# Graph-attention block followed by a two-expert mixture feed-forward layer

A Trainium2 kernel in raw Bass, and a series of changes to it. Each change is traced through the code, then its result is given.

The kernel handles 64 graphs of 128 nodes in 32 pairs, and each engine runs its own program in one block. In the first phase `pipeline` drives 36 skewed steps: the sync queue loads `xin` and `adjin` into four-slot rings, the tensor, scalar and vector engines compute attention, residual and gate, and Pool scatters each finished row of `rows` into the DRAM buffer `slots`, grouped by pair of experts. In the second phase `tiles` and `tiles_skewed` drive 91 tiles of 128 rows: the sync queue loads them, two experts chosen through `desc` are applied, and Pool scatters the results to the output rows. Each driver has a Python prologue, a `Fori` loop whose body is four steps, and a Python tail. Counting semaphores, one per product and, for the DMAs of a ring, one per ring slot, order every writer against its readers and every reuse of a slot.

## The inputs

The reference program's inputs, by name, type and shape:

~~~text
x: float32 [64, 128, 128]
adj: float32 [64, 128, 128]
L0_gnn_W_lin: float32 [128, 128]
L0_gnn_b_lin: float32 [128]
L0_gnn_W_q: float32 [128, 128]
L0_gnn_W_k: float32 [128, 128]
L0_gnn_ln_g: float32 [128]
L0_gnn_ln_b: float32 [128]
L0_ffn_gate_w: float32 [128, 8]
L0_ffn_gate_b: float32 [8]
L0_ffn_W1: float32 [8, 128, 256]
L0_ffn_b1: float32 [8, 256]
L0_ffn_W2: float32 [8, 256, 128]
L0_ffn_b2: float32 [8, 128]
~~~

## The kernel

This version passes the check below. Parts that the changes do not touch are left out, as marked.

~~~python
import concourse.bass as bass
from concourse import mybir
from contextlib import ExitStack
def graph_block_kernel(
    nc: bass.Bass,
    x: bass.AP,
    adj: bass.AP,
    w_lin: bass.AP,
    b_lin: bass.AP,
    w_q: bass.AP,
    w_k: bass.AP,
    ln_g: bass.AP,
    ln_b: bass.AP,
    gate_w: bass.AP,
    gate_b: bass.AP,
    w1: bass.AP,
    b1: bass.AP,
    w2: bass.AP,
    b2: bass.AP,
    out: bass.AP,
):
    f32 = mybir.dt.float32
# ... lines 23 to 26 left out
    ALU = mybir.AluOpType
    ACT = mybir.ActivationFunctionType
    AX = mybir.AxisListType
    ds = bass.ds
    P = 128
    GRAPHS, N, D = x.shape
    E = gate_w.shape[1]
    HID = w1.shape[2]
    H = 4
    HD = D // H
    SCALE = float(HD) ** -0.5
    LEAK = 0.01
    EPS = 1e-5
    TINY = 1.2e-38
    G = 2
    PAIRS = GRAPHS // G
    GD = G * D
    GH = G * H
    NODES = GRAPHS * N
    NP = E * (E - 1) // 2
    REGION = NODES + P
    DUMMY_ROW = NP * REGION
    TILES = (NODES + NP * (P - 1)) // P
    KC = HID // P
    ROW = D + 8
    C_WA, C_WB, C_MEAN, C_RSTD, C_NODE = D, D + 1, D + 2, D + 3, D + 4
    NO_NODE = 1 << 20
# ... lines 54 to 56 left out
    slots = nc.dram_tensor("slots", (DUMMY_ROW + P, ROW), f32).ap()
    ctx = ExitStack()
    with ctx:
        def sb(name, shape, dt=f32):
            return ctx.enter_context(nc.sbuf_tensor(name, shape, dt))
        def pb(name, shape, dt=f32):
            return ctx.enter_context(nc.psum_tensor(name, shape, dt))
        def sem(name):
            return ctx.enter_context(nc.semaphore(name))
# ... lines 66 to 88 left out
        b2_bc = sb("b2_bc", [P, E * D])
        filler = sb("filler", [P, ROW])
        xin = sb("xin", [P, 4, G, D])
        adjin = sb("adjin", [P, 4, G, N])
# ... lines 93 to 120 left out
        xb = sb("xb", [P, 2, G, D])
        rows = sb("rows", [P, 4, G, ROW])
        st3 = sb("st3", [P, 2, G, 6])
        mv3 = sb("mv3", [P, 2, G, 2])
# ... lines 125 to 158 left out
        tilesf = sb("tilesf", [P, NP])
        zero28 = sb("zero28", [P, NP])
        cum = sb("cum", [P, NP])
        past = sb("past", [P, NP])
        scr28 = sb("scr28", [P, NP])
        ge7 = sb("ge7", [P, E - 1])
        scr7 = sb("scr7", [P, E - 1])
        tinfo = sb("tinfo", [P, 8])
        padrow = sb("padrow", [P, NP], i32)
        desc = sb("desc", [1, 3 * P], i32)
        R2 = 4
        rin = sb("rin", [P, R2, ROW])
        rid = sb("rid", [P, R2], u32)
        nx = sb("nx", [P, R2, D])
        xh = sb("xh", [D, R2, P], f32r)
        xo = sb("xo", [D, R2, P], f32r)
        hb = sb("hb", [P, R2, 2 * HID])
        hg = sb("hg", [P, R2, 2 * HID])
        hT = sb("hT", [P, R2, 2 * KC, P])
        ra = sb("ra", [P, R2, D])
        rb = sb("rb", [P, R2, D])
        rc = sb("rc", [P, R2, D])
        ro = sb("ro", [P, R2, D])
        bank = [pb(f"bank{i}", [P, 512]) for i in range(8)]
        pS = [bank[0], bank[1]]
        pE = [bank[2], bank[3]]
        pQK = bank[4]
        pX = bank[5]
        pYT = bank[6]
        pY = bank[7]
        s_const = sem("s_const")
        s_iota_c = sem("s_iota_c")
        s_chain = sem("s_chain")
        s_passed = {e: sem(f"s_passed_{n}") for n, e in (("dve", nc.vector.engine), ("pool", nc.gpsimd.engine))}
        s_iota = sem("s_iota")
        s_par = sem("s_par")
        s_w1 = sem("s_w1")
        s_w1hi = sem("s_w1hi")
        s_w1lo = sem("s_w1lo")
        s_x = [sem(f"s_x{r}") for r in range(4)]
        s_adj = [sem(f"s_adj{r}") for r in range(4)]
        names = ("st1 mv1 ve1 rs1 nrm nTp nrmT qk Xp qkc qkl qT xlb xl S att adjh degc degm degp dis "
                 "Ep adjhT xs YTp yT Yp yv st2 mv2 ve2 rs2 yn yg xb res st3 mv3 ve3 rs3 n3 n3Tp n3T "
                 "Lp lg mx ix zz sp sn rn ez es er w12 ixf ea eb tb pid sel dw sdw sw wa row "
                 "oh seen seen1 rank slott pos base slot").split()
        S = {n: sem("p_" + n) for n in names}
        s_scat = [sem(f"s_scat{r}") for r in range(4)]
        names2 = "nx T1 xh xo L1 hb hg Tg hT L2 ra rb rc ro rid".split()
        Q = {n: sem("q_" + n) for n in names2}
        q_in = [sem(f"q_in{r}") for r in range(R2)]
        q_out = [sem(f"q_out{r}") for r in range(R2)]
        s_cnt = sem("s_cnt")
        s_plan = sem("s_plan")
        s_tin = sem("s_tin")
        s_descp = sem("s_descp")
        s_desc = sem("s_desc")
        s_pad = sem("s_pad")
        block = ctx.enter_context(nc.Block())
        def reached(eng, s, v):
            if isinstance(v, int) and v <= 0:
                return
            eng.wait_ge(s, v)
        def reached_alone(eng, s, v):
            if isinstance(v, int):
                return reached(eng, s, v)
            eng.wait_ge(s, v)
            eng.sem_inc(s_passed[eng.engine], 1)
        STEPS = PAIRS + 4
        FIRST, BODY = 8, 4
        LOOPED = (PAIRS - 1 - FIRST) // BODY * BODY
        def pipeline(eng, step):
            for i in range(FIRST):
                step(i, i)
            with eng.Fori(0, LOOPED // BODY) as turn:
                for k in range(BODY):
                    step(turn * BODY + (FIRST + k), FIRST + k)
            for i in range(FIRST + LOOPED, STEPS):
                step(i, i)
        def live(k, lag):
            return 0 <= k - lag < PAIRS
        WEIGHTS_AT, HI_AT, LO_AT = 2, 6, 7
        T_FIRST = 8
        T_LOOPED = (TILES - T_FIRST) // R2 * R2
        def tiles(eng, step):
            for t in range(T_FIRST):
                step(t, t)
            with eng.Fori(0, T_LOOPED // R2) as turn:
                for k in range(R2):
                    step(turn * R2 + (T_FIRST + k), T_FIRST + k)
            for t in range(T_FIRST + T_LOOPED, TILES):
                step(t, t)
        def ring_count(i, k, per):
            q = k % 4
            if isinstance(i, int):
                return per * ((i - q) // 4 + 1)
            return (i - q) * (per // 4) + per
        def tiles_skewed(eng, step):
            for t in range(T_FIRST):
                step(t, t)
            with eng.Fori(0, T_LOOPED // R2 - 1) as turn:
                for k in range(R2):
                    step(turn * R2 + (T_FIRST + k), T_FIRST + k)
            for t in range(T_FIRST + T_LOOPED - R2, TILES + 2):
                step(t, t)
        @block.sync
        def _(sp_):
            for dst, src in ((wq_sb, w_q), (wk_sb, w_k), (wlin_sb, w_lin), (gatew_sb, gate_w)):
                sp_.dma_start(dst[:, :], src).then_inc(s_par, 16)
            for dst, src in ((blin_bc, b_lin), (lng_bc, ln_g), (lnb_bc, ln_b), (gateb_bc, gate_b)):
                sp_.dma_start(dst[:, :], src.partition_broadcast(P)).then_inc(s_par, 16)
            def step(i, k):
                if isinstance(i, int) and i == WEIGHTS_AT:
                    sp_.dma_start(w1_sb[:, :].rearrange("p (e h) -> p e h", e=E), w1.rearrange("e p h -> p e h")).then_inc(s_w1, 16)
                    sp_.dma_start(w2_sb[:, :, :], w2.rearrange("e (c p) d -> p (e c) d", p=P)).then_inc(s_w1, 16)
                    sp_.dma_start(b1_bc[:, :], b1.rearrange("e h -> (e h)").partition_broadcast(P)).then_inc(s_w1, 16)
                    sp_.dma_start(b2_bc[:, :], b2.rearrange("e d -> (e d)").partition_broadcast(P)).then_inc(s_w1, 16)
                if k + 2 >= PAIRS:
                    return
                r = (k + 2) % 4
                reached(sp_, S["xb"], (i - 1) if k - 1 > 0 else 0)
                reached(sp_, S["adjh"], (i - 1) if k - 1 > 0 else 0)
                sp_.dma_start(xin[:, r, :, :], x_t[:, ds((i + 2) * G, G), :]).then_inc(s_x[r], 16)
                sp_.dma_start(adjin[:, r, :, :], adj_t[:, ds((i + 2) * G, G), :]).then_inc(s_adj[r], 16)
            for p in range(2):
                sp_.dma_start(xin[:, p, :, :], x_t[:, p * G:(p + 1) * G, :]).then_inc(s_x[p], 16)
                sp_.dma_start(adjin[:, p, :, :], adj_t[:, p * G:(p + 1) * G, :]).then_inc(s_adj[p], 16)
            pipeline(sp_, step)
            sp_.wait_ge(s_plan, 1)
            for p in range(NP):
                row = sp_.value_load(padrow[0:1, p:p + 1], min_val=0, max_val=DUMMY_ROW)
                sp_.dma_start(slots[ds(row, P), :], filler[:, :]).then_inc(s_pad, 16)
            sp_.dma_start(slots[DUMMY_ROW:DUMMY_ROW + P, :], filler[:, :]).then_inc(s_pad, 16)
            sp_.wait_ge(s_pad, 16 * (NP + 1))
            for r in range(4):
                sp_.wait_ge(s_scat[r], 16 * G * (PAIRS // 4))
            sp_.wait_ge(s_desc, 1)
            def load_tile(t, k):
                r = k % R2
                reached(sp_, Q["ro"], (t - R2 + 1) if k >= R2 else 0)
                row = sp_.value_load(desc[0:1, ds(t, 1)], min_val=0, max_val=DUMMY_ROW)
                sp_.dma_start(rin[:, r, :], slots[ds(row, P), :]).then_inc(q_in[r], 16)
            tiles(sp_, load_tile)
        @block.tensor
        def _(pe):
            mm = nc.tensor.matmul
            pe.wait_ge(s_const, 1)
            pe.wait_ge(s_iota, 1)
            pe.wait_ge(s_par, 16 * 8)
            def norm_T(i, k):
                b = k % 2
                reached(pe, S["nrm"], i + 1)
                reached(pe, S["qkc"], i)
                for g in range(G):
                    last = nc.tensor.transpose(pQK[:, g * N:(g + 1) * N], nrm[:, b, g, :], ident[:, :])
                last.then_inc(S["nTp"], 1)
            def step(i, k):
                if k == 0:
                    norm_T(0, 0)
                if live(k, 0):
                    b = k % 2
                    reached(pe, S["nrmT"], i + 1)
                    mm(pQK[:, 0:GD], wq_sb[:, :], nrmT[:, b, :, :].rearrange("p g n -> p (g n)"), start=True, stop=True)
                    mm(pQK[:, GD:2 * GD], wk_sb[:, :], nrmT[:, b, :, :].rearrange("p g n -> p (g n)"), start=True, stop=True).then_inc(S["qk"], 1)
                    if k >= 1:
                        reached(pe, S["xlb"], i)
                    if live(k, 3):
                        reached(pe, S["n3T"], i - 2)
                    for g in range(G):
                        last = mm(pX[:, g * D:(g + 1) * D], nrmT[:, b, g, :], wlin_sb[:, :], start=True, stop=True)
                    last.then_inc(S["Xp"], 1)
                if live(k, 1):
                    b = (k - 1) % 2
                    reached(pe, S["adjh"], i)
                    if k >= 2:
# ... lines 333 to 366 left out
                        for h in range(H):
                            last = mm(pYT[h * HD:(h + 1) * HD, g * N:(g + 1) * N], xs[:, b, g, h * HD:(h + 1) * HD],
                                      adjhT[:, b, g, h, :], start=True, stop=True, skip_group_check=True)
                    last.then_inc(S["YTp"], 1)
                if live(k + 1, 0):
                    norm_T(i + 1, k + 1)
                if live(k, 2):
                    b = (k - 2) % 2
                    reached(pe, S["n3"], i - 1)
                    if live(k, 0):
                        reached(pe, S["xlb"], i + 1)
                    for g in range(G):
                        last = nc.tensor.transpose(pX[:, g * N:(g + 1) * N], n3[:, b, g, :], ident[:, :])
                    last.then_inc(S["n3Tp"], 1)
                if live(k, 1):
                    b = (k - 1) % 2
                    reached(pe, S["yT"], i)
                    if k >= 2:
                        reached(pe, S["yv"], i - 1)
                    if live(k, 3):
                        reached(pe, S["slott"], i - 2)
                    for g in range(G):
                        last = nc.tensor.transpose(pY[:, g * D:(g + 1) * D], yT[:, b, g, :], ident[:, :])
                    last.then_inc(S["Yp"], 1)
                if live(k, 2):
                    b = (k - 2) % 2
                    reached(pe, S["n3T"], i - 1)
                    if live(k, 1):
                        reached(pe, S["yT"], i)
                    if live(k, 3):
                        reached(pe, S["lg"], i - 2)
                    for g in range(G):
                        last = mm(pYT[:, g * E:(g + 1) * E], n3T[:, b, g, :], gatew_sb[:, :], start=True, stop=True)
                    last.then_inc(S["Lp"], 1)
            pipeline(pe, step)
            pe.wait_ge(S["slott"], PAIRS)
            pe.wait_ge(S["seen"], PAIRS)
            pe.wait_ge(S["lg"], PAIRS)
            mm(bank[7][:, 0:NP], ones[:, :], seen[:, PAIRS % 4, :], start=True, stop=True).then_inc(s_cnt, 1)
            pe.wait_ge(s_tin, 1)
            for j in range(3):
                last = mm(bank[7][0:1, 128 + j * P:128 + (j + 1) * P], tinfo[:, j:j + 1], ident[:, :], start=True, stop=True)
            last.then_inc(s_descp, 1)
            pe.wait_ge(s_desc, 1)
            pe.wait_ge(s_w1, 16 * 4)
            pe.wait_ge(s_w1lo, 1)
            pe.wait_ge(s_w1hi, 1)
            def first_T(t, k):
                reached(pe, Q["nx"], t + 1)
                if k >= 2:
                    reached(pe, Q["xo"], t - 1)
                nc.tensor.transpose(bank[k % 2][:, 0:P], nx[:, k % R2, :], ident[:, :]).then_inc(Q["T1"], 1)
            def step2(t, k):
                if k == 0:
                    first_T(0, 0)
                if k < TILES:
                    r = k % R2
                    ea_ = pe.value_load(desc[0:1, ds(P + t, 1)], min_val=0, max_val=E - 1)
                    eb_ = pe.value_load(desc[0:1, ds(2 * P + t, 1)], min_val=0, max_val=E - 1)
                    reached(pe, Q["xo"], t + 1)
                    if k >= 2:
                        reached(pe, Q["hb"], t - 1)
                    o = bank[2 + k % 2]
                    for j, e in enumerate((ea_, eb_)):
                        oj = o[:, j * HID:(j + 1) * HID]
                        hi = w1_hi[:, ds(e * HID, HID)]
                        lo = w1_lo[:, ds(e * HID, HID)]
                        mm(oj, xo[:, r, :], hi, start=True, stop=False)
                        mm(oj, xh[:, r, :], lo, start=False, stop=False)
                        last = mm(oj, xh[:, r, :], hi, start=False, stop=True)
                    last.then_inc(Q["L1"], 1)
                if 1 <= k <= TILES:
                    r = (k - 1) % R2
                    reached(pe, Q["hg"], t)
                    if k >= 3:
                        reached(pe, Q["hT"], t - 2)
                    o = bank[4 + (k - 1) % 2]
                    for c in range(2 * KC):
                        last = nc.tensor.transpose(o[:, c * P:(c + 1) * P], hg[:, r, c * P:(c + 1) * P], ident[:, :])
                    last.then_inc(Q["Tg"], 1)
                if k + 1 < TILES:
                    first_T(t + 1, k + 1)
                if k >= 2:
                    r = (k - 2) % R2
                    ea_ = pe.value_load(desc[0:1, ds(P + t - 2, 1)], min_val=0, max_val=E - 1)
                    eb_ = pe.value_load(desc[0:1, ds(2 * P + t - 2, 1)], min_val=0, max_val=E - 1)
                    reached(pe, Q["hT"], t - 1)
                    if k >= 4:
                        reached(pe, Q["ro"], t - 3)
                    o = bank[6 + (k - 2) % 2]
                    w2f = w2_sb[:, :, :].rearrange("p c d -> p (c d)")
                    for j, e in enumerate((ea_, eb_)):
                        for c in range(KC):
                            last = mm(o[:, j * D:(j + 1) * D], hT[:, r, j * KC + c, :],
                                      w2f[:, ds(e * (KC * D) + c * D, D)], start=(c == 0), stop=(c == KC - 1))
                    last.then_inc(Q["L2"], 1)
            tiles_skewed(pe, step2)
        @block.scalar
        def _(act):
            fn = nc.scalar.activation
            def evac_norm(i, k):
                b = k % 2
                reached(act, S["nTp"], i + 1)
                if k >= 2:
                    reached(act, S["Xp"], i - 1)
                fn(nrmT[:, b, :, :], pQK[:, 0:GD].rearrange("p (g n) -> p g n", g=G), ACT.Copy).then_inc(S["nrmT"], 1)
            def step(i, k):
                if k == 0:
                    evac_norm(0, 0)
                if isinstance(i, int) and i == HI_AT:
                    act.wait_ge(s_w1, 16 * 4)
                    fn(w1_hi[:, :], w1_sb[:, :], ACT.Copy).then_inc(s_w1hi, 1)
                if live(k, 0):
                    b = k % 2
                    reached(act, S["qk"], i + 1)
                    if k >= 2:
                        reached(act, S["qkl"], i - 1)
                    fn(qkc[:, b, :, :, :].rearrange("p a g n -> p (a g n)"), pQK[:, :], ACT.Copy).then_inc(S["qkc"], 1)
                if live(k, 1):
                    b = (k - 1) % 2
                    reached(act, S["Ep"], i)
                    if k >= 3:
                        reached(act, S["YTp"], i - 2)
                    for g in range(G):
                        last = fn(adjhT[:, b, g, :, :], pE[g][:, :].rearrange("p (h n) -> p h n", h=H), ACT.Copy)
                    last.then_inc(S["adjhT"], 1)
                if live(k, 0):
                    b = k % 2
                    reached(act, S["qkl"], i + 1)
                    if k >= 2:
                        reached(act, S["S"], i - 1)
                    for h in range(H):
                        rng = slice(h * HD, (h + 1) * HD)
                        last = fn(qbd[rng, b, :, h, :], qkl[rng, b, 0, :, :], ACT.Copy)
                    last.then_inc(S["qT"], 1)
                    reached(act, S["S"], i + 1)
                    if k >= 2:
                        reached(act, S["adjh"], i - 1)
                    for g in range(G):
                        last = fn(att[:, b, g, :, :], pS[g][:, :].rearrange("p (h n) -> p h n", h=H), ACT.Sigmoid, scale=SCALE)
                    last.then_inc(S["att"], 1)
                if live(k, 1):
                    b = (k - 1) % 2
                    reached(act, S["YTp"], i)
                    if k >= 3:
                        reached(act, S["Yp"], i - 2)
                    fn(yT[:, b, :, :], pYT[:, 0:GD].rearrange("p (g n) -> p g n", g=G), ACT.Copy).then_inc(S["yT"], 1)
                if live(k + 1, 0):
                    evac_norm(i + 1, k + 1)
                if live(k, 2):
                    b = (k - 2) % 2
                    reached(act, S["n3Tp"], i - 1)
                    if k >= 4:
                        reached(act, S["Lp"], i - 3)
                    fn(n3T[:, b, :, :], pX[:, 0:GD].rearrange("p (g n) -> p g n", g=G), ACT.Copy).then_inc(S["n3T"], 1)
                if live(k, 3):
                    b = (k - 3) % 2
                    reached(act, S["zz"], i - 2)
                    if k >= 5:
                        reached(act, S["ez"], i - 4)
                    fn(sp[:, b, :, :], zz[:, b, :, :], ACT.Sigmoid).then_inc(S["sp"], 1)
                    fn(sn[:, b, :, :], zz[:, b, :, :], ACT.Sigmoid, scale=-1.0).then_inc(S["sn"], 1)
            act.wait_ge(s_const, 1)
            pipeline(act, step)
            def step2(t, k):
                if k < TILES:
                    r = k % R2
                    reached(act, Q["T1"], t + 1)
                    if k >= R2:
                        reached(act, Q["L1"], t - R2 + 1)
                    fn(xh[:, r, :], bank[k % 2][:, 0:P], ACT.Copy).then_inc(Q["xh"], 1)
                if k >= 1 and k - 1 < TILES:
                    r = (k - 1) % R2
                    reached(act, Q["hb"], t)
                    if k - 1 >= R2:
                        reached(act, Q["Tg"], t - R2)
                    fn(hg[:, r, :], hb[:, r, :], ACT.Gelu).then_inc(Q["hg"], 1)
                    reached(act, Q["Tg"], t)
                    if k - 1 >= R2:
                        reached(act, Q["L2"], t - R2)
                    fn(hT[:, r, :, :], bank[4 + (k - 1) % 2][:, :].rearrange("p (c n) -> p c n", c=2 * KC), ACT.Copy).then_inc(Q["hT"], 1)
            tiles_skewed(act, step2)
        @block.gpsimd
        def _(pool):
            gp = nc.gpsimd
            gp.memset(ident[:, :], 0.0).then_inc(s_iota_c, 1)
            gp.memset(before[:, :], 1.0)
            gp.memset(ones[:, :], 1.0)
            gp.memset(neg_half[:, :], -0.5)
            gp.memset(filler[:, :], 0.0)
            gp.memset(eps_t[:, :], EPS)
            gp.memset(rows[:, :, :, D:ROW], 0.0)
            gp.memset(seen[:, 0, :], 0.0)
            gp.memset(zero28[:, :], 0.0).then_inc(s_iota_c, 1)
            pool.wait_ge(s_iota_c, 2)
            gp.affine_select(out=ident[:, :], in_=ident[:, :], compare_op=ALU.not_equal, fill=1.0, base=0,
                             pattern=[[-1, P]], channel_multiplier=1)
            gp.affine_select(out=before[:, :], in_=before[:, :], compare_op=ALU.is_gt, fill=0.0, base=0,
                             pattern=[[1, P]], channel_multiplier=-1)
            gp.iota(pair_no[:, :], [[1, NP]], base=0, channel_multiplier=0, allow_small_or_imprecise_dtypes=True)
            gp.iota(node_no[:, :], [[N, GRAPHS]], base=0, channel_multiplier=1)
            gp.iota(part_no[:, :], [[1, 1]], base=0, channel_multiplier=1, allow_small_or_imprecise_dtypes=True)
            for b in range(1, E):
                gp.memset(tri[:, b - 1:b], float(b * (b - 1) // 2))
            gp.memset(filler[:, C_NODE:C_NODE + 1].bitcast(i32), NO_NODE).then_inc(s_iota, 1)
            def var_rstd(src, vtmp, dst, sem_in, sem_v, sem_out, i, k, lag, readers):
                b = (k - lag) % 2
                reached(pool, S[sem_in], i + 1 - lag)
                if k - lag >= 2:
                    reached(pool, S[readers], i - 1 - lag)
                gp.tensor_tensor(vtmp[:, b, :], src[:, b, :, 1], eps_t[:, :], ALU.add).then_inc(S[sem_v], 1)
                reached(pool, S[sem_v], i + 1 - lag)
                gp.tensor_tensor(dst[:, b, :], vtmp[:, b, :], neg_half[:, 0:G], ALU.pow).then_inc(S[sem_out], 1)
            def step(i, k):
                if k == 0:
                    var_rstd(mv1, ve1, rs1, "mv1", "ve1", "rs1", 0, 0, 0, "nrm")
                if live(k + 1, 0):
                    var_rstd(mv1, ve1, rs1, "mv1", "ve1", "rs1", i + 1, k + 1, 0, "nrm")
                if live(k, 1):
                    var_rstd(mv2, ve2, rs2, "mv2", "ve2", "rs2", i, k, 1, "yn")
                if live(k, 1):
                    var_rstd(mv3, ve3, rs3, "mv3", "ve3", "rs3", i, k, 1, "row")
                if live(k, 0):
                    b = k % 2
                    reached(pool, S["degc"], i + 1)
                    reached(pool, S["degm"], i + 1)
                    gp.tensor_tensor(degp[:, b, :], degc[:, b, :], neg_half[:, :], ALU.pow).then_inc(S["degp"], 1)
                    reached(pool, S["degp"], i + 1)
                    if live(k, 4):
                        reached(pool, S["yv"], i - 3)
                        reached(pool, S["xs"], i - 3)
                    gp.tensor_tensor(dis[:, k % 4, :], degp[:, b, :], degm[:, b, :], ALU.mult).then_inc(S["dis"], 1)
                if live(k, 4):
                    r = (k - 4) % 4
                    reached(pool, S["slot"], i - 3)
                    reached(pool, S["row"], i - 3)
                    reached_alone(pool, S["wa"], i - 3)
                    for g in range(G):
                        gp.indirect_dma_start(
                            out=slots, out_offset=bass.IndirectOffsetOnAxis(ap=slot[:, r, g:g + 1], axis=0),
                            in_=rows[:, r, g, :], in_offset=None, bounds_check=DUMMY_ROW + P - 1, oob_is_err=True,
                        ).then_inc(s_scat[r], 16)
            pipeline(pool, step)
            def store(t, k):
                r = k % R2
                reached(pool, Q["ro"], t + 1)
                reached_alone(pool, Q["rid"], t + 1)
                gp.indirect_dma_start(
                    out=out_rows, out_offset=bass.IndirectOffsetOnAxis(ap=rid[:, r:r + 1], axis=0),
                    in_=ro[:, r, :], in_offset=None, bounds_check=NODES - 1, oob_is_err=False,
                ).then_inc(q_out[r], 16)
            tiles(pool, store)
            for r in range(R2):
                pool.wait_ge(q_out[r], 16 * len(range(r, TILES, R2)))
        @block.vector
        def _(dve):
            v = nc.vector
            def bc(ap, shape):
                return ap.to_broadcast(shape)
            def norm_stats(i, k):
                b = k % 2
                dve.wait_ge(s_x[k % 4], ring_count(i, k, 16))
                if k >= 2:
                    reached(dve, S["ve1"], i - 1)
                for g in range(G):
                    last = v.bn_stats(st1[:, b, g, :], xin[:, k % 4, g, :])
                last.then_inc(S["st1"], 1)
                reached_alone(dve, S["st1"], i + 1)
                for g in range(G):
                    last = v.bn_aggr(mv1[:, b, g, :], st1[:, b, g, :])
                last.then_inc(S["mv1"], 1)
            def norm_x(i, k):
                b = k % 2
                reached(dve, S["rs1"], i + 1)
                if k >= 2:
                    reached(dve, S["nTp"], i - 1)
                for g in range(G):
                    last = v.tensor_scalar(nrm[:, b, g, :], xin[:, k % 4, g, :], mv1[:, b, g, 0:1], rs1[:, b, g:g + 1],
                                           ALU.subtract, ALU.mult)
                last.then_inc(S["nrm"], 1)
            def per_graph(t):
                return t.rearrange("p (g d) -> p g d", g=G)
            def step(i, k):
                if k == 0:
                    norm_stats(0, 0)
                    norm_x(0, 0)
                if isinstance(i, int) and i == LO_AT:
                    dve.wait_ge(s_w1hi, 1)
                    v.tensor_tensor(w1_lo[:, :], w1_sb[:, :], w1_hi[:, :].bitcast(f32), ALU.subtract).then_inc(s_w1lo, 1)
                if live(k, 0):
                    b = k % 2
                    reached(dve, S["qkc"], i + 1)
                    if k >= 2:
                        reached(dve, S["S"], i - 1)
                        reached(dve, S["qT"], i - 1)
                    qk_in = qkc[:, b, :, :, :].rearrange("p a g n -> p (a g n)")
                    v.scalar_tensor_tensor(qkl[:, b, :, :, :].rearrange("p a g n -> p (a g n)"), qk_in, LEAK, qk_in,
                                           ALU.mult, ALU.max).then_inc(S["qkl"], 1)
                    reached(dve, S["Xp"], i + 1)
                    v.tensor_tensor(xlb[:, b, :, :], per_graph(pX[:, 0:GD]), blin_bc[:, :].unsqueeze(1).to_broadcast([P, G, D]),
                                    ALU.add).then_inc(S["xlb"], 1)
                    reached(dve, S["xlb"], i + 1)
                    v.scalar_tensor_tensor(xl[:, b, :, :].rearrange("p g d -> p (g d)"), xlb[:, b, :, :].rearrange("p g d -> p (g d)"),
                                           LEAK, xlb[:, b, :, :].rearrange("p g d -> p (g d)"), ALU.mult, ALU.max).then_inc(S["xl"], 1)
                if live(k, 1):
                    b = (k - 1) % 2
                    reached(dve, S["dis"], i)
                    reached(dve, S["xl"], i)
                    if k >= 3:
                        reached(dve, S["YTp"], i - 2)
                    v.tensor_tensor(xs[:, b, :, :].rearrange("p g (h d) -> p (g h) d", h=H),
                                    xl[:, b, :, :].rearrange("p g (h d) -> p (g h) d", h=H),
                                    dis[:, (k - 1) % 4, :].unsqueeze(2).to_broadcast([P, GH, HD]), ALU.mult).then_inc(S["xs"], 1)
                if live(k + 1, 0):
                    norm_stats(i + 1, k + 1)
                if live(k, 3):
                    place(i, k)
                if live(k + 1, 0):
                    norm_x(i + 1, k + 1)
                if live(k, 1):
                    update_a(i, k)
                if live(k, 0):
                    edges(i, k, 0)
                if live(k, 1):
                    update_b(i, k)
                if live(k, 0):
                    edges(i, k, 1)
                if live(k, 1):
                    update_c(i, k)
# ... lines 696 to 737 left out
            def update_b(i, k):
# ... lines 739 to 749 left out
                if k - 1 >= 4:
                    dve.wait_ge(s_scat[r], ring_count(j, k - 1, 32) - 32)
                v.tensor_tensor(rows[:, r, :, 0:D], yg[:, b, :, :], xb[:, b, :, :], ALU.add).then_inc(S["res"], 1)
                reached(dve, S["res"], j + 1)
                for g in range(G):
                    last = v.bn_stats(st3[:, b, g, :], rows[:, r, g, 0:D])
                last.then_inc(S["st3"], 1)
                if k >= 3:
# ... lines 758 to 762 left out
            def update_c(i, k):
# ... lines 764 to 768 left out
                for g in range(G):
                    last = v.tensor_scalar(n3[:, b, g, :], rows[:, r, g, 0:D], mv3[:, b, g, 0:1], rs3[:, b, g:g + 1],
                                           ALU.subtract, ALU.mult)
                last.then_inc(S["n3"], 1)
                v.tensor_copy(rows[:, r, :, C_MEAN:C_MEAN + 1], mv3[:, b, :, 0:1])
                v.tensor_copy(rows[:, r, :, C_RSTD:C_RSTD + 1], rs3[:, b, :].unsqueeze(2))
                v.tensor_copy(rows[:, r, :, C_NODE:C_NODE + 1].bitcast(i32),
                              node_no[:, ds(j * G, G)].unsqueeze(2)).then_inc(S["row"], 1)
            def gate(i, k):
# ... lines 778 to 813 left out
            def weights(i, k):
# ... lines 815 to 831 left out
                reached(dve, S["sdw"], j + 1)
                v.tensor_tensor(rows[:, r, :, C_WA], w12[:, b, :, 1], sdw[:, b, :], ALU.add)
                v.tensor_tensor(rows[:, r, :, C_WB], w12[:, b, :, 0], sdw[:, b, :], ALU.subtract).then_inc(S["wa"], 1)
            def place(i, k):
                j, b, r = i - 3, (k - 3) % 2, (k - 3) % 4
                reached(dve, S["rank"], j + 1)
                for g in range(G):
                    last = v.scalar_tensor_tensor(slot_t[:, g, :], oh[:, b, g, :], 1.0, pY[:, GD + g * NP:GD + (g + 1) * NP],
                                                  ALU.mult, ALU.mult, accum_out=pos[:, b, g:g + 1])
                last.then_inc(S["slott"], 1)
                reached(dve, S["slott"], j + 1)
                reached(dve, S["base"], j + 1)
                v.tensor_tensor(slot[:, r, :], base[:, b, :], pos[:, b, :], ALU.add).then_inc(S["slot"], 1)
# ... lines 845 to 850 left out
            def both(i, k):
                step(i, k)
                if live(k, 3):
                    weights(i, k)
                if live(k, 2):
                    gate(i, k)
            pipeline(dve, both)
            n_plan = [0]
            def then(ins):
                n_plan[0] += 1
                ins.then_inc(s_chain, 1)
                dve.wait_ge(s_chain, n_plan[0])
# ... lines 863 to 883 left out
            def head2(t, k):
                r = k % R2
                dve.wait_ge(q_in[r], ring_count(t, k, 16))
                if k >= R2:
                    reached(dve, Q["T1"], t - R2 + 1)
                v.tensor_scalar(nx[:, r, :], rin[:, r, 0:D], rin[:, r, C_MEAN:C_MEAN + 1], rin[:, r, C_RSTD:C_RSTD + 1],
                                ALU.subtract, ALU.mult).then_inc(Q["nx"], 1)
            def step2(t, k):
                if k == 0:
                    head2(0, 0)
                if k < TILES:
                    r = k % R2
                    reached(dve, Q["xh"], t + 1)
                    if k >= R2:
                        reached(dve, Q["L1"], t - R2 + 1)
                    v.tensor_tensor(xo[:, r, :], bank[k % 2][:, 0:P], xh[:, r, :].bitcast(f32), ALU.subtract).then_inc(Q["xo"], 1)
                if k + 1 < TILES:
                    head2(t + 1, k + 1)
                if k >= 2:
# ... lines 903 to 917 left out
                    v.scalar_tensor_tensor(ro[:, r, :], y[:, D:2 * D], wb_, rc[:, r, :], ALU.mult, ALU.add).then_inc(Q["ro"], 1)
                if k < TILES:
                    r = k % R2
                    ea_ = dve.value_load(desc[0:1, ds(P + t, 1)], min_val=0, max_val=E - 1)
# ... lines 922 to 931 left out
_INS = ['x', 'adj', 'L0_gnn_W_lin', 'L0_gnn_b_lin', 'L0_gnn_W_q', 'L0_gnn_W_k', 'L0_gnn_ln_g', 'L0_gnn_ln_b',
        'L0_ffn_gate_w', 'L0_ffn_gate_b', 'L0_ffn_W1', 'L0_ffn_b1', 'L0_ffn_W2', 'L0_ffn_b2']
_OUTS = [((64, 128, 128), 'float32')]
def kernel(**inputs):
    import numpy as _np
    import concourse.bacc as _bacc
    from concourse import mybir as _mybir
    from concourse.bass_utils import run_bass_kernel_spmd as _run
    nc = _bacc.Bacc("TRN2", target_bir_lowering=False, num_devices=1)
    arrays, args = {}, []
    for name in _INS:
        a = _np.ascontiguousarray(inputs[name])
        arrays[f"in_{name}_dram"] = a
        args.append(nc.dram_tensor(f"in_{name}_dram", a.shape, _mybir.dt.from_np(a.dtype), kind="ExternalInput").ap())
    for i, (shape, dtype) in enumerate(_OUTS):
        dt = _mybir.dt.from_np(_np.dtype(dtype))
        args.append(nc.dram_tensor(f"out_{i}_dram", shape, dt, kind="ExternalOutput").ap())
# ... lines 949 to 952 left out
~~~

## The check

Each version is built for the chip and then run in the instruction-level simulator with its race detector on. The run must end, and the outputs must be finite and agree with the reference within bounds. A version can fail by a data race (a PSUM bank conflict among them), a semaphore race, a deadlock, NaN or inf, wrong values, a read of memory that it has not written, or a refusal by the build. The simulator fills memory that was never written with NaN and refuses most reads of bytes that still belong to an earlier tile.

## Change 1, to the kernel above

~~~diff
--- before.py
+++ after.py
@@ -253,12 +253,7 @@
                 return per * ((i - q) // 4 + 1)
             return (i - q) * (per // 4) + per
         def tiles_skewed(eng, step):
-            for t in range(T_FIRST):
-                step(t, t)
-            with eng.Fori(0, T_LOOPED // R2 - 1) as turn:
-                for k in range(R2):
-                    step(turn * R2 + (T_FIRST + k), T_FIRST + k)
-            for t in range(T_FIRST + T_LOOPED - R2, TILES + 2):
+            for t in range(TILES + 2):
                 step(t, t)
         @block.sync
         def _(sp_):
~~~

The change replaces the prologue, `Fori` loop and tail of `tiles_skewed` with one Python loop over all `TILES + 2` steps, so `step2` always gets a plain integer `t` equal to `k`. Two things are to be checked: whether the `value_load` results from `desc` still fit each engine's registers when every step is written out, and whether `ring_count` yields the same `q_in` thresholds in its integer branch.

In `step2` the tensor engine loads `ea_` and `eb_` from `desc`, uses both in the matmuls of the same `if` block, and loads them afresh at `P + t - 2` for the second product. With `TILES` = 11748 // 128 = 91, the 93 steps hold 182 + 182 = 364 such loads. No step reads a value of another step, so two are live at once, as in the loop body. There `turn` also needed a register; here `P + t` is a constant. `_bacc.Bacc` allocates registers, so the written-out form needs no more than the loop.

`head2` waits on `q_in[r]` for `ring_count(t, k, 16)`. One branch gives 16 * ((t - q) // 4 + 1), the other (t - q) * 4 + 16. A trip advances t by 4 from 8, so t - q is a multiple of 4 and both agree. Tile 83 with q = 3 gives 336 either way, and `load_tile` adds 16 for tiles 3, 7, ..., 83, which is 21 * 16 = 336. The old ranges 0–7, 8–83 and 84–92 are the same 93 steps, and each printed guard on `k` has the same value from 8 to 83 as it had for 8 to 11.

Verdict: it passes the check.

Result: the version passed the check.

## Change 2, on top of change 1

~~~diff
--- before.py
+++ after.py
@@ -240,12 +240,7 @@
         T_FIRST = 8
         T_LOOPED = (TILES - T_FIRST) // R2 * R2
         def tiles(eng, step):
-            for t in range(T_FIRST):
-                step(t, t)
-            with eng.Fori(0, T_LOOPED // R2) as turn:
-                for k in range(R2):
-                    step(turn * R2 + (T_FIRST + k), T_FIRST + k)
-            for t in range(T_FIRST + T_LOOPED, TILES):
+            for t in range(TILES):
                 step(t, t)
         def ring_count(i, k, per):
             q = k % 4
@@ -253,7 +248,12 @@
                 return per * ((i - q) // 4 + 1)
             return (i - q) * (per // 4) + per
         def tiles_skewed(eng, step):
-            for t in range(TILES + 2):
+            for t in range(T_FIRST):
+                step(t, t)
+            with eng.Fori(0, T_LOOPED // R2 - 1) as turn:
+                for k in range(R2):
+                    step(turn * R2 + (T_FIRST + k), T_FIRST + k)
+            for t in range(T_FIRST + T_LOOPED - R2, TILES + 2):
                 step(t, t)
         @block.sync
         def _(sp_):
~~~

The change writes out every step of `tiles`, which drives `load_tile` and `store`, and gives `tiles_skewed` back its prologue, `Fori` loop and tail. Two things are to be checked: whether the unrolled and looped engines still agree on every count of `q_in` and `Q["ro"]`, and whether `store` stays ordered after `Q["rid"]` when `reached_alone` takes its integer branch, without the increment of `s_passed`.

`load_tile` adds 16 to `q_in[r]` per tile, with r = t % 4. The looped `head2` waits for (t - q) * 4 + 16: tile 50 gives 208, and tiles 2, 6, ..., 50 are 13 loads of 16, also 208. Before it refills a slot, `load_tile` waits for `Q["ro"]` at t - 3, the increment of tile t - 4, which used that slot last. `store` waits for t + 1. The closing waits on `q_out[r]` want 23, 23, 23 and 22 stores of 16, together the 91 that are written out. The two forms agree on every count.

With an integer, `reached_alone` returns `reached(eng, s, v)`, which issues `eng.wait_ge(s, v)` because t + 1 is at least 1. The other branch issues the same wait first and then raises `s_passed`. The Trainium skill, "DMA: Bandwidth & Descriptors", places a DMA's semaphore wait on the issuing sequencer before dispatch. The wait on `Q["rid"]` precedes `indirect_dma_start` in Pool's program either way, so `rid` is complete before the scatter uses it.

Verdict: it passes the check.

Result: the version passed the check.

## Change 3, to the kernel above

~~~diff
--- before.py
+++ after.py
@@ -227,12 +227,7 @@
         FIRST, BODY = 8, 4
         LOOPED = (PAIRS - 1 - FIRST) // BODY * BODY
         def pipeline(eng, step):
-            for i in range(FIRST):
-                step(i, i)
-            with eng.Fori(0, LOOPED // BODY) as turn:
-                for k in range(BODY):
-                    step(turn * BODY + (FIRST + k), FIRST + k)
-            for i in range(FIRST + LOOPED, STEPS):
+            for i in range(STEPS):
                 step(i, i)
         def live(k, lag):
             return 0 <= k - lag < PAIRS
~~~

The change replaces the prologue, `Fori` loop and tail of `pipeline` with one Python loop over `STEPS`, so every `step` receives plain integers. Two things are to be checked: whether the `live` guards and the `HI_AT` and `LO_AT` tests select the same work at every step with `k` equal to `i`, and whether the integer branch of `ring_count` gives the same thresholds for `s_x` and `s_scat`.

`HI_AT` is 6 and `LO_AT` is 7, both below `FIRST` = 8, so each test met a plain integer and was true once. Steps 8 to 27 now carry integers too, and none of them equals 6 or 7. `LOOPED` is 23 // 4 * 4 = 20, so the loop covered i = 8 to 27 with k = 8 to 11. For those k every `live` with lag 0 to 4 and `live(k + 1, 0)` is true, and for k = 27 as well, since 28 < 32; the sync step's `k + 2 >= PAIRS` stays false, since 29 < 32. The loop kept i - k a multiple of 4, so `k % 2` and `k % 4` name the same slots. The work selected is the same.

For `s_x` the branches give 16 * ((i - q) // 4 + 1) and (i - q) * 4 + 16. Pair 27, q = 3, gives 112 in both, and slot 3 has had seven loads of 16. For `s_scat` the call `ring_count(j, k - 1, 32) - 32` becomes 32 * ((j - q) // 4) or (j - q) * 8. At j - q = 24 both are 192: six earlier pairs in the slot, two scatters of 16 each.

Verdict: it passes the check.

Result: the version passed the check.
